# A change to a kernel

A Trainium2 kernel in raw Bass. Each change is traced through the code before it is run; then its result is given, and at the end why.

## The inputs

From the reference program:

~~~python
kernel_name = 'mk_xattn_ffn_d1_seqx_r8_d2ed59'
~~~

The reference program's inputs, by name, type and shape:

~~~text
x: float32 [8, 128, 256]
ctx_2048: float32 [8, 128, 256]
L0_xattn_Wq: float32 [256, 256]
L0_xattn_Wk: float32 [64, 256]
L0_xattn_Wv: float32 [64, 256]
L0_xattn_Wfc: float32 [256, 256]
L0_xattn_bfc: float32 [256]
L0_ffn_Wr: float32 [64, 256]
L0_ffn_router_bias: float32 [64]
L0_ffn_affinity: float32 [64, 4]
L0_ffn_te_W1: float32 [128, 256]
L0_ffn_te_b1: float32 [128]
L0_ffn_te_W2: float32 [4, 128]
L0_ffn_te_b2: float32 [4]
L0_ffn_Wg: float32 [64, 256, 64]
L0_ffn_Wu: float32 [64, 256, 64]
L0_ffn_Wd: float32 [64, 64, 256]
L0_ffn_Sg: float32 [2, 256, 256]
L0_ffn_Su: float32 [2, 256, 256]
L0_ffn_Sd: float32 [2, 256, 256]
~~~

## The kernel

This version passes the check below. Parts that the changes do not touch are left out, as marked.

~~~python
from contextlib import ExitStack
import concourse.bass as bass
# ... lines 3 to 8 stand in the diff
P = 128
B, T, D = 8, 128, 256
NC = D // P
HEADS, GROUPS = 32, 8
J = HEADS // GROUPS
HD = D // HEADS
STRIP = 32
SG = P // STRIP
NG = GROUPS // SG
E, F = 64, 64
TOPK = 4
H_SHARED = 256
N_SHARED = 2
ND = 4
TOK = B * T
HALF = TOK // 2
SHARED_UNITS = N_SHARED * H_SHARED // P
EXPERT_UNITS = E * F // P
UNITS = SHARED_UNITS + EXPERT_UNITS
EPS = 1e-5
# ... lines 29 to 34 stand in the diff
    with ExitStack() as stack:
        def sb(name, shape, dt=F32):
            return stack.enter_context(nc.sbuf_tensor(name, shape, dt))
        def sem(name):
            return stack.enter_context(nc.semaphore(name))
        bank = [stack.enter_context(nc.psum_tensor(f"bank{i}", [P, 512], F32)) for i in range(8)]
        S_ps, ST_ps, O_ps, MA, MB = bank[0:2], bank[2:4], bank[4:6], bank[6], bank[7]
        G_ps, U_ps = bank[0], bank[1]
        ACC = [bank[2:4], bank[4:6]]
        ident = sb("ident", [P, P])
        onesel_raw = sb("onesel_raw", [2 * HEADS, GROUPS * P])
        onesel = sb("onesel", [2 * HEADS, GROUPS * P], F32R)
        jmask = sb("jmask", [2 * HEADS, J])
        inv_t = sb("inv_t", [P, 2])
# ... lines 49 to 51 left out
        wr_n = sb("wr_n", [E, D])
        w1_n = sb("w1_n", [P, D])
        w2_n = sb("w2_n", [ND, P])
        aff_n = sb("aff_n", [E, ND])
        wqT = sb("wqT", [P, NC * D])
# ... lines 57 to 64 stand in the diff
        bfc_b = sb("bfc_b", [P, D])
        b1_c = sb("b1_c", [P, 1])
        b2_b = sb("b2_b", [B, ND])
        rbias_b = sb("rbias_b", [P, E])
# ... lines 69 to 80 stand in the diff
        krep = sb("krep", [P, GROUPS * STRIP], F32R)
        qT = [sb(f"qT{i}", [P, NG * J * T], F32R) for i in range(2)]
        kT = [sb(f"kT{i}", [P, NG * SG * T], F32R) for i in range(2)]
# ... lines 84 to 86 left out
        ml = sb("ml", [P, 2, HEADS, 2], F32R)
        Dm = sb("Dm", [2 * HEADS, J * T], F32R)
        Pr = [sb(f"Pr{g}", [P, J * T]) for g in range(GROUPS)]
        O_sb = [sb(f"O_sb{i}", [P, J * T]) for i in range(NG)]
# ... lines 91 to 97 stand in the diff
        h1T = sb("h1T", [P, B])
        td = sb("td", [B, ND])
        tdm = sb("tdm", [B, 1])
        tds = sb("tds", [B, 1])
        tdr = sb("tdr", [B, 1])
# ... lines 103 to 108 stand in the diff
        rep = sb("rep", [P, B, E + 8])
        sel = sb("sel", [P, B, E])
        lmax = sb("lmax", [P, B])
        ex = sb("ex", [P, B, E])
        z_all = sb("z_all", [P, B])
        z_top = sb("z_top", [P, B])
        cw = sb("cw", [P, B, E])
        cT = sb("cT", [E, TOK])
        raw = [sb(f"raw{i}", [P, 3 * D]) for i in range(2)]
        whi = [sb(f"whi{i}", [P, 3 * D], F32R) for i in range(2)]
        wlo = [sb(f"wlo{i}", [P, 3 * D], F32R) for i in range(2)]
        cb = [sb(f"cb{i}", [P, TOK]) for i in range(2)]
        sil = [sb(f"sil{i}", [P, HALF]) for i in range(2)]
        su = [sb(f"su{i}", [P, HALF]) for i in range(2)]
        hh = [sb(f"hh{i}", [P, HALF]) for i in range(2)]
        hhi = [sb(f"hhi{i}", [P, HALF], F32R) for i in range(2)]
        hlo = [sb(f"hlo{i}", [P, HALF], F32R) for i in range(2)]
        yT = sb("yT", [P, NC, TOK])
        y = sb("y", [P, B * D])
        NW = ["ident", "wq", "wkv", "onesel", "jmask", "wfc", "wr", "w1", "w2", "aff", "bfc", "b1", "b2", "rbias"]
        arrived = {n: sem(f"arrived_{n}") for n in NW}
        x_first, x_rest = sem("x_first"), sem("x_rest")
        ctx_arrived = [sem(f"ctx_arrived{i}") for i in range(2)]
        raw_in = [sem(f"raw_in{i}") for i in range(2)]
        cb_in = [sem(f"cb_in{i}") for i in range(2)]
        c_out = sem("c_out")
        y_out = sem("y_out")
# ... lines 136 to 153 stand in the diff
                return 0 <= k < B
            for n in range(FIRST_N, LOOP[0]):
                body(n, n % 2, has)
# ... lines 157 to 163 left out
        def wait(eng, s, value):
            if isinstance(value, int) and value <= 0:
                return
            eng.wait_ge(s, value)
        block = stack.enter_context(nc.Block())
        @block.sync
        def _(sp):
# ... lines 171 to 215 left out
            with sp.Fori(1, B // 2) as t:
                for i in range(2):
                    sp.wait_ge(pe_T1, 2 * t + i - 1)
                    sp.dma_start(ctx_in[i][:], ctx.rearrange("b p d -> (b p) d")[bass.ds((2 * t + i) * P, P), :])\
                      .then_inc(ctx_arrived[i], 16)
            for u in range(2, SHARED_UNITS):
                sp.wait_ge(g_wlo, u - 1)
                load_unit(u % 2, *shared(u))
# ... lines 224 to 230 stand in the diff
                load_combine(u % 2, u)
            with sp.Fori((SHARED_UNITS + 2) // 2, (UNITS) // 2) as t:
                u = 2 * t
                for i in range(2):
                    sp.wait_ge(g_wlo, u + i - 1)
# ... lines 236 to 290 left out
                u = 2 * t
                for i in range(2):
                    split(i, u + i, 24 * u + 48, True)
# ... lines 294 to 301 stand in the diff
                if has(n + 1):
                    k = n + 1
                    act.wait_ge(pe_QKT, 3 * k + 1)
                    wait(act, pe_ST, 8 * k - 8)
                    if isinstance(k, int) and k < 2:
                        act.wait_ge(g_zero, k + 1)
                    for s in range(SG):
                        last = nc.scalar.activation(
# ... lines 310 to 314 left out
                for g in range(GROUPS):
                    if has(n):
                        act.wait_ge(pe_ST, 8 * n + g + 1)
                        wait(act, pe_PV, 2 * n - 1 + g // SG)
                        nc.scalar.activation(Pr[g][:], ST_ps[g % 2][:], exp, scale=SCALE).then_inc(a_exp, 1)
                    if g == 0 and has(n - 1):
                        evac_O(n - 1, 1)
                    if g == 3 and has(n + 2):
                        k = n + 2
# ... lines 324 to 329 stand in the diff
                        nc.scalar.activation(attnT[:], MB[:, 0:D], copy).then_inc(a_attnT, 1)
                    if g == 5 and has(n + 2):
                        k = n + 2
                        act.wait_ge(pe_PJ, k + 1)
                        wait(act, pe_QKT, 3 * k)
# ... lines 335 to 341 left out
                        nc.scalar.activation(qv[:, :, 0:4:2, :],
                                             MA[:, 0:D].rearrange("p (h a d) -> p h a d", h=HEADS, a=1)
                                             .broadcast_to([P, HEADS, 2, HD]), copy).then_inc(a_qkv, 1)
                    if g == 6 and has(n):
                        evac_O(n, 0)
            def evac_O(k, G):
                act.wait_ge(pe_PV, 2 * k + G + 1)
# ... lines 349 to 362 stand in the diff
                for m in range(2):
                    s = slice(m * D, (m + 1) * D)
                    if pairs:
                        ins = nc.scalar.activation(whi[i][:, s].rearrange("p (c e f) -> p c e f", c=NC, e=2),
                                                   raw[i][:, s].rearrange("p (e c f) -> p c e f", c=NC, e=2), copy)
                    else:
                        ins = nc.scalar.activation(whi[i][:, s], raw[i][:, s], copy)
                ins.then_inc(a_whi, 1)
                wait(act, pe_D, 2 * u - 2)
                nc.scalar.activation(whi[i][:, 2 * D:], raw[i][:, 2 * D:], copy).then_inc(a_whi, 1)
            def silu(v, half):
                act.wait_ge(pe_G, v + 1)
                wait(act, v_su, v - 1)
                nc.scalar.activation(sil[half][:], G_ps[:], ACT.Silu).then_inc(a_sil, 1)
            def hidden_hi(v, half):
# ... lines 378 to 387 stand in the diff
                    silu(v, half)
                    if half == 0:
                        if u + 1 < SHARED_UNITS:
                            weights_hi(1 - u % 2, u + 1, 48 * ((u + 1) // 2 + 1), False)
# ... lines 392 to 401 stand in the diff
                u = 2 * t
                for i in range(2):
# ... lines 404 to 409 left out
            for u in range(UNITS - 2, UNITS):
                for half in range(2):
                    silu(2 * u + half, half)
                    if half == 0 and u + 1 < UNITS:
                        weights_hi(1, u + 1, 24 * (UNITS - 2) + 48, True)
                    hidden_hi(2 * u + half, half)
            act.wait_ge(pe_D, 2 * UNITS)
            for half in range(2):
# ... lines 418 to 461 stand in the diff
                                        AX_X, ALU.max).then_inc(v_max, 1)
            def normalise(k, G):
                src = (MA, MB)[G][:].rearrange("p (j s r) -> p j s r", j=J, s=SG)
                dve.wait_ge(pe_OT, 2 * k + G + 1)
                r = rec[:, G, :].rearrange("p (j s a) -> p j s a", j=J, a=1)
                nc.vector.reciprocal(r, src[:, :, :, HD:HD + 1]).then_inc(v_rec, 1)
                dve.wait_ge(v_rec, 2 * k + G + 1)
                wait(dve, pe_AT, k)
                nc.vector.tensor_tensor(attn[:, G * P:(G + 1) * P].rearrange("p (s j d) -> p j s d", s=SG, j=J),
# ... lines 471 to 476 stand in the diff
                    nc.vector.tensor_copy(qT[1 - odd][:, J * T:], MB[:]).then_inc(v_qT, 1)
# ... lines 478 to 490 stand in the diff
                        kv = krep[:].rearrange("p (g r d) -> p g r d", g=GROUPS, r=4)
                        nc.vector.tensor_tensor(kv[:, :, 2:4, :],
                                                MA[:, D:D + 64].rearrange("p (g a d) -> p g a d", g=GROUPS, a=1)
                                                .broadcast_to([P, GROUPS, 2, HD]), kv[:, :, 0:2, :].bitcast(F32), ALU.subtract)
# ... lines 495 to 507 left out
                if has(n - 1):
# ... lines 509 to 512 left out
                    row = xb_all[:, bass.ds(k * D, D)]
                    nc.vector.tensor_tensor(row, MB[:, 0:D], row, ALU.add).then_inc(v_x2, 1)
                if has(k1):
                    dve.wait_ge(pe_MT, k1 + 1)
                    wait(dve, pe_ST, 8 * k1)
                    if isinstance(k1, int) and k1 == 0:
                        dve.wait_ge(arrived["jmask"], 16)
                    nc.vector.tensor_tensor(Dm[:].rearrange("p (j t) -> p j t", j=J),
# ... lines 521 to 608 stand in the diff
                if n_cb is None:
                    wait(dve, v_hlo, v - 1)
                    nc.vector.tensor_tensor(hh[half][:], U_ps[:], sil[half][:], ALU.mult).then_inc(v_su, 1)
                    dve.wait_ge(v_su, v + 1)
                    nc.vector.engine_nop().then_inc(v_h, 1)
                else:
# ... lines 615 to 617 left out
                    nc.vector.tensor_tensor(hh[half][:], su[half][:], cb[i][:, half * HALF:(half + 1) * HALF],
                                            ALU.mult).then_inc(v_h, 1)
                dve.wait_ge(a_hhi, v + 1)
                nc.vector.tensor_tensor(hlo[half][:], hh[half][:], hhi[half][:].bitcast(F32), ALU.subtract).then_inc(v_hlo, 1)
            for v in range(2 * SHARED_UNITS):
# ... lines 623 to 629 stand in the diff
                    for half in range(2):
                        hidden(2 * (u + i) + half, half, i, 16 * (u - SHARED_UNITS) + 32)
            dve.wait_ge(pe_D, 2 * UNITS)
            for half in range(2):
                nc.vector.tensor_copy(yT[:, 1, half * HALF:(half + 1) * HALF], ACC[half][1][:]).then_inc(v_yT, 1)
# ... lines 635 to 639 left out
        def _(pe):
            mm = nc.tensor.matmul
            def turn(out_, in_):
                k = in_.shape[0]
                return nc.tensor.transpose(out_, in_, ident[0:k, 0:k])
# ... lines 645 to 659 left out
            for c in range(NC):
                last = turn(bank[2][:, NC * P + c * E:NC * P + (c + 1) * E], wr_n[:, c:D:NC])
            last.then_inc(pe_w, 1)
            for n_ in ("w1", "w2", "aff"):
                pe.wait_ge(arrived[n_], 16)
            for c in range(NC):
                turn(bank[3][:, c * P:(c + 1) * P], w1_n[:, c:D:NC])
            turn(bank[3][:, NC * P:NC * P + ND], w2_n[:])
# ... lines 668 to 674 stand in the diff
                def scores_by_query(i):
                    k, G, o = n + 1, i // J, 1 - odd
                    if i == 0:
                        pe.wait_ge(a_kT, k + 1)
                        pe.wait_ge(a_qT, k + 1)
# ... lines 680 to 683 left out
                    if i > 1:
                        pe.wait_ge(v_max, 8 * k + i - 1)
                    mm(S_ps[i % 2][:], qT[o][:, i * T:(i + 1) * T], kT[o][:, G * SG * T:(G + 1) * SG * T],
                       start=True, stop=True).then_inc(pe_S, 1)
                def scores_by_key(g):
# ... lines 689 to 694 stand in the diff
                    mm(ST_ps[g % 2][:], onesel[:, g * P:(g + 1) * P], Dm[:], start=False, stop=True).then_inc(pe_ST, 1)
                def values(k, par, G):
                    pe.wait_ge(g_V, k + 1)
                    pe.wait_ge(a_exp, 8 * k + SG * G + SG)
                    wait(pe, a_O, 2 * k - 1 + G)
                    for s in range(SG):
                        g = SG * G + s
                        last = mm(O_ps[G][rows(s), :], Vw[par][:, g * STRIP:(g + 1) * STRIP], Pr[g][:], start=True, stop=True)
# ... lines 703 to 713 left out
                if has(n + 1):
# ... lines 715 to 717 left out
                    for G in range(NG):
                        last = turn(S_ps[0][:, G * T:(G + 1) * T], krep[:, G * P:(G + 1) * P].bitcast(F32))
# ... lines 720 to 723 left out
                for g in range(GROUPS):
                    if has(n):
                        scores_by_key(g)
                    if g == 0 and has(n + 1):
                        wait(pe, v_x2, n - 1)
                        query_operand(n + 1, 1)
                    if g == 1 and has(n - 1):
                        if has(n + 1):
                            pe.wait_ge(a_qT, n + 2)
                        heads_by_query(n - 1, 0)
                    if g == 2 and has(n - 1):
                        if has(n + 1):
                            pe.wait_ge(v_qT, n + 2)
                        else:
                            pe.wait_ge(v_x2, n - 1)
                        heads_by_query(n - 1, 1)
                    if g == 3 and has(n + 2):
# ... lines 741 to 744 left out
                        elif has(n + 1):
                            pe.wait_ge(v_qT, n + 2)
                        pe.wait_ge(v_xn, k + 1)
                        for c in range(NC):
                            turn(MB[:, c * T:(c + 1) * T], xn[:, c * P:(c + 1) * P])
# ... lines 750 to 755 stand in the diff
                            pe.wait_ge(a_xcT, n + 3)
                        for c in range(NC):
                            last = turn(MB[:, c * T:(c + 1) * T], attn[:, c * P:(c + 1) * P])
                        last.then_inc(pe_AT, 1)
# ... lines 760 to 766 stand in the diff
                        for c in range(NC):
                            mm(MA[:, 0:D], xcT[:, c * T:(c + 1) * T], wqT[:, c * D:(c + 1) * D], start=(c == 0), stop=(c == NC - 1))
                        for c in range(NC):
                            last = mm(MA[:, D:D + P], xcT[:, D + c * T:D + (c + 1) * T], wkvT[:, c * P:(c + 1) * P],
# ... lines 771 to 774 left out
                    if g == 7 and has(n - 1):
                        pe.wait_ge(a_attnT, n)
                        for c in range(NC):
                            last = mm(MB[:, 0:D], attnT[:, c * T:(c + 1) * T], wfcT[:, c * D:(c + 1) * D],
# ... lines 779 to 783 left out
                if has(n + 1):
                    k = n + 1
                    pe.wait_ge(v_ml, k + 1)
                    if isinstance(k, int) and k == 0:
# ... lines 788 to 806 stand in the diff
            def domains_logits():
# ... lines 808 to 827 stand in the diff
                    if b % (B // 2) == B // 2 - 1:
                        last.then_inc(pe_cT, 1)
            def product(out_, w_hi, w_lo, r_hi, r_lo, chunks, first, last_):
                n_ = 3 * len(chunks)
                i = 0
                for c in chunks:
                    for w, r in ((w_hi, r_hi), (w_hi, r_lo), (w_lo, r_hi)):
                        ins = mm(out_, w(c), r(c), start=(first and i == 0), stop=(last_ and i == n_ - 1))
                        i += 1
                return ins
            def gate_up(v, half, i):
                t = slice(half * HALF, (half + 1) * HALF)
                for m, (bank_, free, done) in enumerate(((G_ps, a_sil, pe_G), (U_ps, v_su, pe_U))):
                    wait(pe, free, v)
                    product(bank_[:], lambda c: whi[i][:, m * D + c * P:m * D + (c + 1) * P],
                            lambda c: wlo[i][:, m * D + c * P:m * D + (c + 1) * P],
                            lambda c: x2hi[:, c, t], lambda c: x2lo[:, c, t], range(NC), True, True).then_inc(done, 1)
            def down(v, half, i, first=False, last_=False):
                pe.wait_ge(v_hlo, v + 1)
                for dh in range(NC):
                    ins = product(ACC[half][dh][:], lambda c: whi[i][:, 2 * D + dh * P:2 * D + (dh + 1) * P],
# ... lines 849 to 862 stand in the diff
            def two_units(u, final=False):
                for i in range(2):
# ... lines 865 to 875 left out
            for q in range(4):
                if q >= 2:
                    pe.wait_ge(v_y, q - 1)
                for b in (2 * q, 2 * q + 1):
                    for dh in range(NC):
# ... lines 881 to 889 stand in the diff
def kernel(**inputs):
    import numpy as _np
# ... lines 892 to 896 left out
    rows = _np.arange(2 * HEADS)
# ... lines 898 to 906 left out
~~~

## The check

Each version is built for the chip and then run in the instruction-level simulator with its race detector on. The run must end, and the outputs must be finite and agree with the reference within bounds. A version can fail by a data race, a semaphore race, a deadlock, NaN or inf, wrong values, a read of memory that it has not written, or a refusal by the build. The simulator fills memory that was never written with NaN and refuses most reads of bytes that still belong to an earlier tile. The race detector takes semaphore waits and drains, with what follows from them, as order. Queue order serves between TensorE's matmuls and transposes, except in the row-tile case below; on another engine it does not order a compute instruction's write after an earlier compute instruction's read, whatever the distance. It also counts as data races, when nothing orders them, two engines on one PSUM bank and 32-partition quadrant, reads included; two matmuls from different row tiles of one tiling mode into one bank and quadrant; and two Pool instructions in which different Q7 cores both read or both write the same 16 partitions, the cores being counted from each operand's start partition. A wait on an engine's compute instruction covers its earlier compute instructions. Most reads of SBUF or PSUM bytes last written under another tensor's name are refused, padding included.

## Change 1, to the kernel above

~~~diff
--- before.py
+++ after.py
@@ -3,6 +3,7 @@
 from concourse import mybir
 F32 = mybir.dt.float32
 F32R = mybir.dt.float32r
+I32 = mybir.dt.int32
 ACT = mybir.ActivationFunctionType
 ALU = mybir.AluOpType
 AX_X = mybir.AxisListType.X
@@ -29,6 +30,15 @@
 SCALE = float(HD) ** -0.5
 GUARD = 1e-8
 FAR = 3.0e38
+GATE = ("logits without the domains' share", "domain logits", "their maximum", "domain logits less their maximum",
+        "one over the domains' sum", "half the domain shares", "shares by domain", "shares for every token",
+        "logits", "largest logit", "logits less their maximum", "logits with bias", "eight largest",
+        "four largest and fillers", "four largest struck out", "chosen", "sum of exp", "exp of the chosen",
+        "their sum", "guarded sum", "one over it", "combine weights", "combine weights by expert")
+LN_STEPS = 13
+ROOT_GUESS = float(0x5F375A86)
+def gate_step(name):
+    return GATE.index(name) + 1
 def build(nc, x, ctx, Wq, Wk, Wv, Wfc, bfc, Wr, rbias, aff, W1, b1, W2, b2, Wg, Wu, Wd, Sg, Su, Sd,
           ident_d, onesel_d, jmask_d, out):
     c_dram = nc.dram_tensor("combine_scratch", (E, TOK), F32, kind="Internal").ap()
@@ -57,8 +67,7 @@
         wfcT = sb("wfcT", [P, NC * D])
         wkvT = sb("wkvT", [P, NC * P])
         wrT = sb("wrT", [P, NC * E])
-        wrT_hi = sb("wrT_hi", [P, NC * E], F32R)
-        wrT_lo = sb("wrT_lo", [P, NC * E], F32R)
+        wrT_hl = sb("wrT_hl", [P, NC, 2, E], F32R)
         w1T = sb("w1T", [P, NC * P])
         w2T = sb("w2T", [P, ND])
         affT = sb("affT", [ND, E])
@@ -69,12 +78,11 @@
         x_all = sb("x_all", [P, B * D])
         ctx_in = [sb(f"ctx_in{i}", [P, D]) for i in range(2)]
         xb_all = sb("xb_all", [P, B * D])
-        stats = [sb(f"stats{i}", [P, B * 6]) for i in range(2)]
-        mv = [sb(f"mv{i}", [P, B * 2]) for i in range(2)]
-        var = [sb(f"var{i}", [P, B]) for i in range(2)]
-        std = [sb(f"std{i}", [P, B]) for i in range(2)]
-        rstd = [sb(f"rstd{i}", [P, B]) for i in range(2)]
-        newton = sb("newton", [P, B])
+        stats = sb("stats", [P, 2, 6])
+        mv = sb("mv", [P, 2, 2])
+        var = sb("var", [P, 2])
+        rstd = sb("rstd", [P, 2])
+        newton = sb("newton", [P, 2])
         xn = sb("xn", [P, D])
         xcT = sb("xcT", [P, 2 * D])
         qrep = sb("qrep", [P, HEADS * STRIP], F32R)
@@ -91,7 +99,7 @@
         rec = sb("rec", [P, NG, J * SG])
         attn = sb("attn", [P, D])
         attnT = sb("attnT", [P, D])
-        x2n = [sb(f"x2n{i}", [P, D]) for i in range(2)]
+        x2n = sb("x2n", [P, D])
         x2hi = sb("x2hi", [P, NC, TOK], F32R)
         x2lo = sb("x2lo", [P, NC, TOK], F32R)
         xmT = sb("xmT", [P, NC, B])
@@ -103,6 +111,7 @@
         tdn = sb("tdn", [B, ND])
         tdT = sb("tdT", [ND, B])
         tdb = sb("tdb", [ND, B * T])
+        lg_hi = sb("lg_hi", [P, B, E])
         lg = sb("lg", [P, B, E])
         lb = sb("lb", [P, B, E + 8])
         top = sb("top", [P, B, 8])
@@ -136,18 +145,17 @@
         pe_w = sem("pe_w")
         pe_T1, pe_PJ, pe_QKT, pe_S, pe_MT, pe_ST, pe_PV, pe_OT, pe_AT, pe_FC, pe_XT = (
             sem(f"pe_{n}") for n in ("T1", "PJ", "QKT", "S", "MT", "ST", "PV", "OT", "AT", "FC", "XT"))
-        pe_h1, pe_td, pe_tdT, pe_logits, pe_cT = (sem(f"pe_{n}") for n in ("h1", "td", "tdT", "logits", "cT"))
+        pe_lg, pe_h1, pe_td, pe_tdT, pe_dom, pe_cT = (sem(f"pe_{n}") for n in ("lg", "h1", "td", "tdT", "dom", "cT"))
         pe_G, pe_U, pe_D, pe_Y = (sem(f"pe_{n}") for n in ("G", "U", "D", "Y"))
-        a_w, a_std, a_xcT, a_qkv, a_kT, a_qT, a_exp, a_O, a_attnT, a_x2hi = (
-            sem(f"a_{n}") for n in ("w", "std", "xcT", "qkv", "kT", "qT", "exp", "O", "attnT", "x2hi"))
-        a_h1, a_td, a_ex, a_sil, a_hhi, a_whi, a_yT = (sem(f"a_{n}") for n in ("h1", "td", "ex", "sil", "hhi", "whi", "yT"))
-        (v_w, v_const, v_stat, v_ln, v_ln2, v_xn, v_lo, v_qT, v_max, v_mhi, v_ml, v_D, v_rec, v_norm, v_x2,
-         v_stat2, v_x2n, v_x2lo) = (
-            sem(f"v_{n}") for n in ("w", "const", "stat", "ln", "ln2", "xn", "lo", "qT", "max", "mhi", "ml",
-                                    "D", "rec", "norm", "x2", "stat2", "x2n", "x2lo"))
+        a_w, a_xcT, a_qkv, a_kT, a_qT, a_exp, a_O, a_attnT, a_x2hi = (
+            sem(f"a_{n}") for n in ("w", "xcT", "qkv", "kT", "qT", "exp", "O", "attnT", "x2hi"))
+        a_lg, a_h1, a_td, a_ex, a_sil, a_hhi, a_whi, a_yT = (sem(f"a_{n}") for n in ("lg", "h1", "td", "ex", "sil", "hhi", "whi", "yT"))
+        (v_w, v_const, v_ln, v_xn, v_lo, v_qT, v_max, v_mhi, v_ml, v_D, v_rec, v_norm, v_x2, v_x2n, v_x2lo) = (
+            sem(f"v_{n}") for n in ("w", "const", "ln", "xn", "lo", "qT", "max", "mhi", "ml", "D", "rec", "norm",
+                                    "x2", "x2n", "x2lo"))
         v_gate, v_su, v_h, v_hlo, v_yT, v_y = (sem(f"v_{n}") for n in ("gate", "su", "h", "hlo", "yT", "y"))
         g_const, g_zero, g_xb, g_V, g_wlo = (sem(f"g_{n}") for n in ("const", "zero", "xb", "V", "wlo"))
-        FIRST_N, LAST_N = -2, B
+        FIRST_N, LAST_N = -2, B + 1
         LOOP = (2, 6)
         def iterations(eng, body):
             def has(k):
@@ -224,7 +232,7 @@
             for u in range(SHARED_UNITS, SHARED_UNITS + 2):
                 wait(sp, g_wlo, u - 1)
                 load_unit(u % 2, *experts(u))
-            sp.wait_ge(v_gate, GATE_STEPS)
+            sp.wait_ge(v_gate, gate_step("combine weights by expert"))
             sp.dma_start(c_dram, cT[:]).then_inc(c_out, 16)
             sp.wait_ge(c_out, 16)
             for u in range(SHARED_UNITS, SHARED_UNITS + 2):
@@ -294,8 +302,6 @@
         @block.scalar
         def _(act):
             copy, exp = ACT.Copy, ACT.Exp
-            act.wait_ge(v_ln, 1)
-            nc.scalar.activation(std[0][:], var[0][:], ACT.Sqrt).then_inc(a_std, 1)
             act.wait_ge(pe_w, 2)
             nc.scalar.activation(wfcT[:], bank[1][:], copy).then_inc(a_w, 1)
             def body(n, odd, has):
@@ -324,6 +330,12 @@
                         act.wait_ge(pe_T1, k + 1)
                         wait(act, pe_PJ, k)
                         nc.scalar.activation(xcT[:], MB[:], copy).then_inc(a_xcT, 1)
+                    if g == 4 and has(n - 2):
+                        k = n - 2
+                        act.wait_ge(pe_XT, k + 1)
+                        nc.scalar.activation(xmT[:, :, bass.ds(k, 1)], MA[:, D:D + NC].rearrange("p (c a) -> p c a", a=1), copy)
+                        nc.scalar.activation(x2hi[:, :, bass.ds(k * T, T)], MA[:, 0:D].rearrange("p (c t) -> p c t", c=NC),
+                                             copy).then_inc(a_x2hi, 1)
                     if g == 4 and has(n - 1):
                         act.wait_ge(pe_AT, n)
                         wait(act, pe_FC, n - 1)
@@ -349,14 +361,6 @@
                 wait(act, pe_OT, 2 * k - 1 + G)
                 nc.scalar.activation(O_sb[G][:], O_ps[G][:], copy).then_inc(a_O, 1)
             iterations(act, body)
-            act.wait_ge(v_ln2, 1)
-            nc.scalar.activation(std[1][:], var[1][:], ACT.Sqrt).then_inc(a_std, 1)
-            for k in range(B):
-                m = bank[k % 4]
-                act.wait_ge(pe_XT, k + 1)
-                nc.scalar.activation(xmT[:, :, k:k + 1], m[:, D:D + NC].rearrange("p (c a) -> p c a", a=1), copy)
-                nc.scalar.activation(x2hi[:, :, k * T:(k + 1) * T], m[:, 0:D].rearrange("p (c t) -> p c t", c=NC),
-                                     copy).then_inc(a_x2hi, 1)
             def weights_hi(i, u, n_raw, pairs):
                 act.wait_ge(raw_in[i], n_raw)
                 wait(act, pe_U, 2 * u - 2)
@@ -378,10 +382,14 @@
                 act.wait_ge(v_h, v + 1)
                 wait(act, pe_D, v - 1)
                 nc.scalar.activation(hhi[half][:], hh[half][:], copy).then_inc(a_hhi, 1)
-            weights_hi(0, 0, 48, False)
+            for i in range(2):
+                act.wait_ge(pe_lg, i + 1)
+                nc.scalar.activation(lg_hi[:, i * B // 2:(i + 1) * B // 2, :],
+                                     ACC[1][i][:].rearrange("p (b m e) -> p b m e", b=B // 2, m=2)[:, :, 0, :], copy).then_inc(a_lg, 1)
             act.wait_ge(pe_h1, 1)
             act.wait_ge(arrived["b1"], 16)
             nc.scalar.activation(h1T[:], MA[:, 0:B], ACT.Gelu, bias=b1_c[:, 0:1]).then_inc(a_h1, 1)
+            weights_hi(0, 0, 48, False)
             for u in range(SHARED_UNITS):
                 for half in range(2):
                     v = 2 * u + half
@@ -392,10 +400,10 @@
                         else:
                             weights_hi(0, u + 1, 24 * (u + 1) + 48, True)
                     if v == 1:
-                        act.wait_ge(v_gate, 3)
+                        act.wait_ge(v_gate, gate_step("domain logits less their maximum"))
                         nc.scalar.activation(td[:], td[:], exp, accum_out=tds[:, 0:1]).then_inc(a_td, 1)
-                    if v == 4:
-                        act.wait_ge(v_gate, GATE_EX)
+                    if v == 3:
+                        act.wait_ge(v_gate, gate_step("logits less their maximum"))
                         nc.scalar.activation(ex[:], ex[:], exp).then_inc(a_ex, 1)
                     hidden_hi(v, half)
             with act.Fori((SHARED_UNITS) // 2, (UNITS - 2) // 2) as t:
@@ -418,44 +426,41 @@
                 nc.scalar.activation(yT[:, 0, half * HALF:(half + 1) * HALF], ACC[half][0][:], copy).then_inc(a_yT, 1)
         @block.vector
         def _(dve):
-            nc.vector.memset(td[:], 0.0)
+            nc.vector.memset(mv[:], 1.0).then_inc(v_const, 1)
             dve.wait_ge(pe_w, 1)
             for cG in range(NC * NG):
                 nc.vector.tensor_copy(wqT[:, cG * P:(cG + 1) * P].rearrange("p (j s d) -> p j s d", j=J, s=SG),
                                       bank[0][:, cG * P:(cG + 1) * P].rearrange("p (s j d) -> p j s d", j=J, s=SG))
             dve.wait_ge(pe_w, 3)
             nc.vector.tensor_copy(wkvT[:], bank[2][:, 0:NC * P]).then_inc(v_w, 1)
-            dve.wait_ge(arrived["onesel"], 16)
-            nc.vector.tensor_copy(onesel[:], onesel_raw[:]).then_inc(v_const, 1)
-            def aggregate(i, done):
-                for b in range(B):
-                    last = nc.vector.bn_aggr(mv[i][:, 2 * b:2 * b + 2], stats[i][:, 6 * b:6 * b + 6])
-                last.then_inc(done, 1)
-                dve.wait_ge(done, B + 1)
-            def inverse_deviation(i, done):
-                v = mv[i][:].rearrange("p (b m) -> p b m", m=2)[:, :, 1]
-                nc.vector.tensor_scalar(var[i][:], v, EPS, None, ALU.add).then_inc(done, 1)
-                dve.wait_ge(a_std, i + 1)
-                nc.vector.reciprocal(rstd[i][:], std[i][:]).then_inc(done, 1)
-                dve.wait_ge(done, 2)
-                nc.vector.tensor_tensor(newton[:], rstd[i][:], rstd[i][:], ALU.mult).then_inc(done, 1)
-                dve.wait_ge(done, 3)
-                nc.vector.tensor_tensor(newton[:], newton[:], var[i][:], ALU.mult).then_inc(done, 1)
-                dve.wait_ge(done, 4)
-                nc.vector.tensor_scalar(newton[:], newton[:], -0.5, 1.5, ALU.mult, ALU.add).then_inc(done, 1)
-                dve.wait_ge(done, 5)
-                nc.vector.tensor_tensor(rstd[i][:], rstd[i][:], newton[:], ALU.mult).then_inc(done, 1)
-                dve.wait_ge(done, 6)
-            def layernorm(i, src, k, dst, done):
-                nc.vector.tensor_scalar(dst, src, mv[i][:, bass.ds(2 * k, 1)], rstd[i][:, bass.ds(k, 1)],
-                                        ALU.subtract, ALU.mult).then_inc(done, 1)
-            dve.wait_ge(x_first, 16)
-            dve.wait_ge(x_rest, 16)
-            for b in range(B):
-                nc.vector.bn_stats(stats[0][:, 6 * b:6 * b + 6], x_all[:, b * D:(b + 1) * D]).then_inc(v_stat, 1)
-            dve.wait_ge(v_stat, B)
-            aggregate(0, v_stat)
-            inverse_deviation(0, v_ln)
+            dve.wait_ge(v_const, 1)
+            def deviations(n, has):
+                done = [LN_STEPS * (n - FIRST_N)]
+                def step(ins):
+                    done[0] = done[0] + 1
+                    ins.then_inc(v_ln, 1)
+                    dve.wait_ge(v_ln, done[0])
+                sides = [(i, k, rows) for i, k, rows in ((0, n + 2, x_all), (1, n - 2, xb_all)) if has(k)]
+                for i, k, rows in sides:
+                    if i == 1:
+                        dve.wait_ge(v_x2, k + 1)
+                    elif isinstance(k, int) and k < 2:
+                        dve.wait_ge((x_first, x_rest)[k], 16)
+                    last = nc.vector.bn_stats(stats[:, i, :], rows[:, bass.ds(k * D, D)])
+                step(last)
+                for i, k, rows in sides:
+                    last = nc.vector.bn_aggr(mv[:, i, :], stats[:, i, :])
+                step(last)
+                step(nc.vector.tensor_scalar(var[:], mv[:, :, 1], EPS, None, ALU.add))
+                step(nc.vector.tensor_scalar(rstd[:].bitcast(I32), var[:].bitcast(I32), -0.5, ROOT_GUESS, ALU.mult, ALU.add))
+                for _ in range(3):
+                    step(nc.vector.scalar_tensor_tensor(out=newton[:], in0=rstd[:], scalar=-0.5, in1=rstd[:],
+                                                        op0=ALU.mult, op1=ALU.mult))
+                    step(nc.vector.tensor_tensor(newton[:], newton[:], var[:], ALU.mult))
+                    step(nc.vector.scalar_tensor_tensor(out=rstd[:], in0=newton[:], scalar=1.5, in1=rstd[:],
+                                                        op0=ALU.add, op1=ALU.mult))
+            def layernorm(i, src, dst, done):
+                nc.vector.tensor_scalar(dst, src, mv[:, i, 0:1], rstd[:, i:i + 1], ALU.subtract, ALU.mult).then_inc(done, 1)
             def maximum(k, par, g):
                 dve.wait_ge(pe_S, 8 * k + g + 1)
                 nc.vector.tensor_reduce(mx[par][:, J * g:J * g + J], S_ps[g % 2][:].rearrange("p (j t) -> p j t", j=J),
@@ -471,6 +476,7 @@
                                         src[:, :, :, 0:HD], r.broadcast_to([P, J, SG, HD]), ALU.mult).then_inc(v_norm, 1)
             def body(n, odd, has):
                 k1 = n + 1
+                deviations(n, has)
                 if has(k1):
                     dve.wait_ge(pe_QKT, 3 * k1 + 3)
                     wait(dve, pe_ST, 8 * k1 - 8)
@@ -478,13 +484,22 @@
                 if has(n + 2):
                     k = n + 2
                     wait(dve, pe_T1, k)
-                    layernorm(0, x_all[:, bass.ds(k * D, D)], k, xn[:], v_xn)
+                    layernorm(0, x_all[:, bass.ds(k * D, D)], xn[:], v_xn)
+                if has(n - 2):
+                    k = n - 2
+                    wait(dve, pe_XT, k)
+                    layernorm(1, xb_all[:, bass.ds(k * D, D)], x2n[:], v_x2n)
                 for g in range(GROUPS):
                     if has(k1):
                         for i in SCORES_AT[g]:
                             maximum(k1, 1 - odd, i)
                     if g in (1, 2) and has(n - 1):
                         normalise(n - 1, g - 1)
+                    if g == 4 and has(n - 2):
+                        k = n - 2
+                        dve.wait_ge(a_x2hi, k + 1)
+                        nc.vector.tensor_tensor(x2lo[:, :, bass.ds(k * T, T)], MA[:, 0:D].rearrange("p (c t) -> p c t", c=NC),
+                                                x2hi[:, :, bass.ds(k * T, T)].bitcast(F32), ALU.subtract).then_inc(v_x2lo, 1)
                     if g == 5 and has(n + 2):
                         k = n + 2
                         dve.wait_ge(a_qkv, k + 1)
@@ -521,88 +536,84 @@
                                             S_ps[1][0:2 * HEADS, 0:T].rearrange("p (a t) -> p a t", a=1).broadcast_to([2 * HEADS, J, T]),
                                             jmask[:].rearrange("p (j a) -> p j a", a=1).broadcast_to([2 * HEADS, J, T]),
                                             ALU.mult).then_inc(v_D, 1)
-                if has(n - 1):
-                    dve.wait_ge(v_x2, n)
-                    nc.vector.bn_stats(stats[1][:, bass.ds(6 * (n - 1), 6)], row).then_inc(v_stat2, 1)
                 if isinstance(n, int) and n == -2:
+                    dve.wait_ge(arrived["onesel"], 16)
+                    nc.vector.tensor_copy(onesel[:], onesel_raw[:]).then_inc(v_const, 1)
                     nc.vector.tensor_copy(wrT[:], bank[2][:, NC * P:NC * P + NC * E]).then_inc(v_w, 1)
                     dve.wait_ge(v_w, 2)
-                    nc.vector.tensor_copy(wrT_hi[:], wrT[:]).then_inc(v_w, 1)
+                    w = wrT[:].rearrange("p (c e) -> p c e", c=NC)
+                    nc.vector.tensor_copy(wrT_hl[:, :, 0, :], w).then_inc(v_w, 1)
                     dve.wait_ge(v_w, 3)
-                    nc.vector.tensor_tensor(wrT_lo[:], wrT[:], wrT_hi[:].bitcast(F32), ALU.subtract).then_inc(v_w, 1)
+                    nc.vector.tensor_tensor(wrT_hl[:, :, 1, :], w, wrT_hl[:, :, 0, :].bitcast(F32), ALU.subtract).then_inc(v_w, 1)
                     dve.wait_ge(pe_w, 4)
                     nc.vector.tensor_copy(w1T[:], bank[3][:, 0:NC * P])
                     nc.vector.tensor_copy(w2T[:], bank[3][:, NC * P:NC * P + ND])
                     nc.vector.tensor_copy(affT[:], bank[3][0:ND, NC * P + 64:NC * P + 64 + E]).then_inc(v_w, 1)
             iterations(dve, body)
-            dve.wait_ge(v_stat2, B)
-            aggregate(1, v_stat2)
-            inverse_deviation(1, v_ln2)
-            def x2_low(k):
-                dve.wait_ge(a_x2hi, k + 1)
-                t = slice(k * T, (k + 1) * T)
-                nc.vector.tensor_tensor(x2lo[:, :, t], bank[k % 4][:, 0:D].rearrange("p (c t) -> p c t", c=NC),
-                                        x2hi[:, :, t].bitcast(F32), ALU.subtract).then_inc(v_x2lo, 1)
-            for k in range(B):
-                wait(dve, pe_XT, k - 1)
-                layernorm(1, xb_all[:, k * D:(k + 1) * D], k, x2n[k % 2][:], v_x2n)
-                if k >= 1:
-                    x2_low(k - 1)
-            x2_low(B - 1)
-            steps = [0]
-            def step(ins):
-                steps[0] += 1
+            steps = []
+            def step(name, ins):
+                steps.append(name)
                 ins.then_inc(v_gate, 1)
-                dve.wait_ge(v_gate, steps[0])
+                dve.wait_ge(v_gate, gate_step(name))
+            def logits_sum():
+                for i in range(2):
+                    b = slice(i * B // 2, (i + 1) * B // 2)
+                    dve.wait_ge(a_lg, i + 1)
+                    last = nc.vector.tensor_tensor(lg[:, b, :], ACC[1][i][:].rearrange("p (b m e) -> p b m e", b=B // 2, m=2)[:, :, 1, :],
+                                                   lg_hi[:, b, :], ALU.add)
+                step("logits without the domains' share", last)
             def domains_in():
                 dve.wait_ge(pe_td, 1)
                 dve.wait_ge(arrived["b2"], 16)
-                step(nc.vector.tensor_tensor(td[:], MB[0:B, 0:ND], b2_b[:], ALU.add))
-                step(nc.vector.tensor_reduce(tdm[:], td[:], AX_X, ALU.max))
-                step(nc.vector.tensor_scalar(td[:], td[:], tdm[:, 0:1], None, ALU.subtract))
+                step("domain logits", nc.vector.tensor_tensor(td[:], MB[0:B, 0:ND], b2_b[:], ALU.add))
+                step("their maximum", nc.vector.tensor_reduce(tdm[:], td[:], AX_X, ALU.max))
+                step("domain logits less their maximum", nc.vector.tensor_scalar(td[:], td[:], tdm[:, 0:1], None, ALU.subtract))
             def domains_out():
                 dve.wait_ge(a_td, 1)
-                step(nc.vector.reciprocal(tdr[:], tds[:]))
-                step(nc.vector.tensor_scalar(tdn[:], td[:], tdr[:, 0:1], 0.5, ALU.mult, ALU.mult))
+                step("one over the domains' sum", nc.vector.reciprocal(tdr[:], tds[:]))
+                step("half the domain shares", nc.vector.tensor_scalar(tdn[:], td[:], tdr[:, 0:1], 0.5, ALU.mult, ALU.mult))
             def domains_spread():
                 dve.wait_ge(pe_tdT, 1)
-                step(nc.vector.tensor_copy(tdT[:], MA[0:ND, 0:B]))
-                step(nc.vector.tensor_copy(tdb[:].rearrange("p (b t) -> p b t", b=B),
-                                           tdT[:].rearrange("p (b a) -> p b a", a=1).broadcast_to([ND, B, T])))
+                step("shares by domain", nc.vector.tensor_copy(tdT[:], MA[0:ND, 0:B]))
+                step("shares for every token", nc.vector.tensor_copy(
+                    tdb[:].rearrange("p (b t) -> p b t", b=B), tdT[:].rearrange("p (b a) -> p b a", a=1).broadcast_to([ND, B, T])))
+            def logits_whole():
+                dve.wait_ge(pe_dom, 1)
+                dve.wait_ge(arrived["rbias"], 16)
+                step("logits", nc.vector.tensor_tensor(lg[:], MB[:].rearrange("p (b e) -> p b e", b=B), lg[:], ALU.add))
+                step("largest logit", nc.vector.tensor_reduce(lmax[:], lg[:], AX_X, ALU.max))
+                step("logits less their maximum", nc.vector.tensor_tensor(
+                    ex[:], lg[:], lmax[:].rearrange("p (b a) -> p b a", a=1).broadcast_to([P, B, E]), ALU.subtract))
             def top_experts():
-                dve.wait_ge(pe_logits, 1)
-                dve.wait_ge(arrived["rbias"], 16)
-                src = MB[:].rearrange("p (b e) -> p b e", b=B)
                 dve.wait_ge(g_const, 5)
-                nc.vector.tensor_copy(lg[:], src)
-                step(nc.vector.tensor_tensor(lb[:, :, 0:E], src,
-                                             rbias_b[:].rearrange("p (a e) -> p a e", a=1).broadcast_to([P, B, E]), ALU.add))
-                step(nc.vector.tensor_reduce(lmax[:], lg[:], AX_X, ALU.max))
-                step(nc.vector.tensor_tensor(ex[:], lg[:], lmax[:].rearrange("p (b a) -> p b a", a=1).broadcast_to([P, B, E]),
-                                             ALU.subtract))
+                step("logits with bias", nc.vector.tensor_tensor(
+                    lb[:, :, 0:E], lg[:], rbias_b[:].rearrange("p (a e) -> p a e", a=1).broadcast_to([P, B, E]), ALU.add))
                 for b in range(B):
                     ins = nc.vector.max(top[:, b, :], lb[:, b, 0:E])
-                step(ins)
-                step(nc.vector.memset(top[:, :, TOPK:8], FAR))
+                step("eight largest", ins)
+                step("four largest and fillers", nc.vector.memset(top[:, :, TOPK:8], FAR))
                 for b in range(B):
                     ins = nc.vector.match_replace(rep[:, b, :], top[:, b, :], lb[:, b, :], -FAR)
-                step(ins)
-                step(nc.vector.tensor_tensor(sel[:], rep[:, :, 0:E], lb[:, :, 0:E], ALU.not_equal))
+                step("four largest struck out", ins)
+                step("chosen", nc.vector.tensor_tensor(sel[:], rep[:, :, 0:E], lb[:, :, 0:E], ALU.not_equal))
             def combine():
                 dve.wait_ge(a_ex, 1)
-                step(nc.vector.tensor_reduce(z_all[:], ex[:], AX_X, ALU.add))
-                step(nc.vector.tensor_tensor(ex[:], ex[:], sel[:], ALU.mult))
-                step(nc.vector.tensor_reduce(z_top[:], ex[:], AX_X, ALU.add))
-                step(nc.vector.scalar_tensor_tensor(out=z_all[:], in0=z_all[:], scalar=GUARD, in1=z_top[:],
-                                                    op0=ALU.mult, op1=ALU.add))
-                step(nc.vector.reciprocal(z_top[:], z_all[:]))
-                step(nc.vector.tensor_tensor(cw[:], ex[:], z_top[:].rearrange("p (b a) -> p b a", a=1).broadcast_to([P, B, E]),
-                                             ALU.mult))
+                step("sum of exp", nc.vector.tensor_reduce(z_all[:], ex[:], AX_X, ALU.add))
+                step("exp of the chosen", nc.vector.tensor_tensor(ex[:], ex[:], sel[:], ALU.mult))
+                step("their sum", nc.vector.tensor_reduce(z_top[:], ex[:], AX_X, ALU.add))
+                step("guarded sum", nc.vector.scalar_tensor_tensor(out=z_all[:], in0=z_all[:], scalar=GUARD, in1=z_top[:],
+                                                                   op0=ALU.mult, op1=ALU.add))
+                step("one over it", nc.vector.reciprocal(z_top[:], z_all[:]))
+                step("combine weights", nc.vector.tensor_tensor(
+                    cw[:], ex[:], z_top[:].rearrange("p (b a) -> p b a", a=1).broadcast_to([P, B, E]), ALU.mult))
             def combine_by_expert():
                 for i, m in enumerate((MA, MB)):
                     dve.wait_ge(pe_cT, i + 1)
-                    step(nc.vector.tensor_copy(cT[:, i * HALF:(i + 1) * HALF], m[0:E, :]))
-            gate = {0: domains_in, 1: domains_out, 2: domains_spread, 3: top_experts, 4: combine, 6: combine_by_expert}
+                    last = nc.vector.tensor_copy(cT[:, i * HALF:(i + 1) * HALF], m[0:E, :])
+                step("combine weights by expert", last)
+            logits_sum()
+            gate = {0: domains_in, 1: domains_out, 2: domains_spread, 3: logits_whole, 4: top_experts, 5: combine,
+                    6: combine_by_expert}
             def hidden(v, half, i, n_cb):
                 dve.wait_ge(pe_U, v + 1)
                 dve.wait_ge(a_sil, v + 1)
@@ -623,7 +634,7 @@
                 if v in gate:
                     gate[v]()
                 hidden(v, v % 2, 0, None)
-            assert steps[0] == GATE_STEPS, steps
+            assert tuple(steps) == GATE, steps
             with dve.Fori((SHARED_UNITS) // 2, (UNITS) // 2) as t:
                 u = 2 * t
                 for i in range(2):
@@ -668,7 +679,6 @@
             turn(bank[3][0:ND, NC * P + 64:NC * P + 64 + E], aff_n[:]).then_inc(pe_w, 1)
             pe.wait_ge(v_w, 1)
             pe.wait_ge(a_w, 1)
-            pe.wait_ge(v_const, 1)
             def rows(s):
                 return slice(s * STRIP, (s + 1) * STRIP)
             def body(n, odd, has):
@@ -689,6 +699,8 @@
                     G = g // SG
                     if g == 0:
                         pe.wait_ge(v_D, n + 1)
+                        if isinstance(n, int) and n == 0:
+                            pe.wait_ge(v_const, 2)
                     wait(pe, a_exp, 8 * n + g - 1)
                     mm(ST_ps[g % 2][:], kT[odd][:, g * T:(g + 1) * T], qT[odd][:, G * J * T:(G + 1) * J * T],
                        start=True, stop=False)
@@ -750,6 +762,18 @@
                         for c in range(NC):
                             last = turn(MB[:, D + c * T:D + (c + 1) * T], ctx_in[odd][:, c * P:(c + 1) * P])
                         last.then_inc(pe_T1, 1)
+                    if g == 4 and has(n - 2):
+                        k = n - 2
+                        pe.wait_ge(v_x2n, k + 1)
+                        if isinstance(k, int) and k == 0:
+                            pe.wait_ge(g_const, 4)
+                        if has(n - 1):
+                            pe.wait_ge(v_norm, 2 * (n - 1) + 1)
+                        for c in range(NC):
+                            turn(MA[:, c * T:(c + 1) * T], x2n[:, c:D:NC])
+                        for c in range(NC):
+                            last = mm(MA[:, D + c:D + c + 1], x2n[:, c:D:NC], inv_t[:, 0:1], start=True, stop=True)
+                        last.then_inc(pe_XT, 1)
                     if g == 4 and has(n - 1):
                         pe.wait_ge(v_norm, 2 * n)
                         if has(n + 2):
@@ -760,7 +784,9 @@
                     if g == 5 and has(n + 2):
                         k = n + 2
                         pe.wait_ge(a_xcT, k + 1)
-                        if has(n - 1):
+                        if has(n - 2):
+                            pe.wait_ge(v_x2lo, n - 1)
+                        elif has(n - 1):
                             pe.wait_ge(v_norm, 2 * (n - 1) + 1)
                         elif has(n + 1):
                             pe.wait_ge(a_qT, n + 2)
@@ -788,19 +814,18 @@
                         pe.wait_ge(g_const, 3)
                     turn(S_ps[1][:, 0:T], ml[:].rearrange("p z h a -> p (z h a)").bitcast(F32)).then_inc(pe_MT, 1)
             iterations(pe, body)
-            for k in range(B):
-                m = bank[k % 4]
-                pe.wait_ge(v_x2n, k + 1)
-                pe.wait_ge(g_const, 4)
-                wait(pe, v_x2lo, k - 3)
-                for c in range(NC):
-                    turn(m[:, c * T:(c + 1) * T], x2n[k % 2][:, c:D:NC])
-                for c in range(NC):
-                    last = mm(m[:, D + c:D + c + 1], x2n[k % 2][:, c:D:NC], inv_t[:, 0:1], start=True, stop=True)
-                last.then_inc(pe_XT, 1)
-            def domains_hidden():
+            def logits():
                 pe.wait_ge(v_x2lo, B)
                 pe.wait_ge(v_w, 5)
+                for b in range(B):
+                    o = ACC[1][b // (B // 2)][:, (b % (B // 2)) * 2 * E:(b % (B // 2) + 1) * 2 * E]
+                    parts = [(c, xs) for c in range(NC) for xs in (x2hi, x2lo)]
+                    for i, (c, xs) in enumerate(parts):
+                        last = mm(o, xs[:, c, b * T:(b + 1) * T], wrT_hl[:, c].rearrange("p m e -> p (m e)"),
+                                  start=(i == 0), stop=(i == len(parts) - 1))
+                    if b % (B // 2) == B // 2 - 1:
+                        last.then_inc(pe_lg, 1)
+            def domains_hidden():
                 for c in range(NC):
                     last = mm(MA[:, 0:B], w1T[:, c * P:(c + 1) * P], xmT[:, c, :], start=(c == 0), stop=(c == NC - 1))
                 last.then_inc(pe_h1, 1)
@@ -808,20 +833,15 @@
                 pe.wait_ge(a_h1, 1)
                 mm(MB[0:B, 0:ND], h1T[:], w2T[:], start=True, stop=True).then_inc(pe_td, 1)
             def domains_turn():
-                pe.wait_ge(v_gate, 5)
+                pe.wait_ge(v_gate, gate_step("half the domain shares"))
                 turn(MA[0:ND, 0:B], tdn[:]).then_inc(pe_tdT, 1)
-            def logits():
-                pe.wait_ge(v_gate, 7)
+            def domains_share():
+                pe.wait_ge(v_gate, gate_step("shares for every token"))
                 for b in range(B):
-                    o = MB[:, b * E:(b + 1) * E]
-                    t = slice(b * T, (b + 1) * T)
-                    parts = [(c, xs, ws) for c in range(NC) for xs in (x2hi, x2lo) for ws in (wrT_hi, wrT_lo)]
-                    for i, (c, xs, ws) in enumerate(parts):
-                        mm(o, xs[:, c, t], ws[:, c * E:(c + 1) * E], start=(i == 0), stop=False)
-                    last = mm(o, tdb[:, t], affT[:], start=False, stop=True)
-                last.then_inc(pe_logits, 1)
+                    last = mm(MB[:, b * E:(b + 1) * E], tdb[:, b * T:(b + 1) * T], affT[:], start=True, stop=True)
+                last.then_inc(pe_dom, 1)
             def combine_turn():
-                pe.wait_ge(v_gate, GATE_CW)
+                pe.wait_ge(v_gate, gate_step("combine weights"))
                 for b in range(B):
                     m = (MA, MB)[b // (B // 2)]
                     last = turn(m[0:E, (b % (B // 2)) * T:(b % (B // 2) + 1) * T], cw[:, b, :])
@@ -849,14 +869,17 @@
                                   lambda c: wlo[i][:, 2 * D + dh * P:2 * D + (dh + 1) * P],
                                   lambda c: hhi[half][:], lambda c: hlo[half][:], range(1), first, last_)
                 ins.then_inc(pe_D, 1)
+            logits()
             domains_hidden()
-            gate = {0: domains_logits, 1: domains_turn, 2: logits, 5: combine_turn}
+            gate = {0: domains_logits, 1: domains_turn, 2: domains_share, 5: combine_turn}
             for v in range(2 * SHARED_UNITS):
                 u, half = divmod(v, 2)
                 if half == 0:
                     pe.wait_ge(g_wlo, u + 1)
                 gate_up(v, half, u % 2)
                 if v >= 1:
+                    if v == 2:
+                        pe.wait_ge(v_gate, gate_step("logits without the domains' share"))
                     down(v - 1, 1 - half, (v - 1) // 2 % 2, first=(v - 1 < 2))
                 if v in gate:
                     gate[v]()
@@ -881,9 +904,6 @@
                         last = turn(bank[q % 2][:, (b % 2) * D + dh * P:(b % 2) * D + (dh + 1) * P],
                                     yT[:, dh, b * T:(b + 1) * T])
                 last.then_inc(pe_Y, 1)
-GATE_EX = 10
-GATE_CW = 20
-GATE_STEPS = 22
 _INS = ["x", "ctx_2048", "L0_xattn_Wq", "L0_xattn_Wk", "L0_xattn_Wv", "L0_xattn_Wfc", "L0_xattn_bfc", "L0_ffn_Wr",
         "L0_ffn_router_bias", "L0_ffn_affinity", "L0_ffn_te_W1", "L0_ffn_te_b1", "L0_ffn_te_W2", "L0_ffn_te_b2",
         "L0_ffn_Wg", "L0_ffn_Wu", "L0_ffn_Wd", "L0_ffn_Sg", "L0_ffn_Su", "L0_ffn_Sd"]
~~~

### Trace

1. The diff, in order:
   - `I32`, `GATE` (23 names), `LN_STEPS = 13`, `ROOT_GUESS`: new constants. `wrT_hl` merges two weight tensors.
   - `stats`, `mv`, `var`, `rstd`, `newton` shrink to two sides. `x2n` becomes one buffer. `lg_hi`, `pe_lg`, `pe_dom`, `a_lg` appear.
   - `LAST_N` becomes 9.
   - ScalarE: both Sqrt blocks and the tail go. At g == 4, `xmT` and `x2hi` are read from `MA`. `lg_hi` evacuates `ACC[1]`. `weights_hi(0, 0, ...)` moves.
   - VectorE: `deviations`, a second layernorm, `x2lo` at g == 4, the `onesel` copy moved, named gate steps.
   - TensorE: x2n transposes into `MA` at g == 4, new waits at g == 5, `logits`, `domains_share`, a wait before `down(1)`.

2. Count of `v_ln`. Each call makes 1 + 1 + 1 + 1 + 3·3 = 13 steps, and its base is `LN_STEPS * (n - FIRST_N)`: 0 at n = -2, 52 at n = 2, 143 at n = 9. Side 0 exists for n = -2..5 and side 1 for n = 2..9, so `last` always exists and no iteration is skipped. The wait values match the running count.

3. Is any of the small statistics read unwritten or overwritten early? `memset(mv[:], 1.0).then_inc(v_const, 1)` and `dve.wait_ge(v_const, 1)` supply the absent side. The write of `mv` at n comes after a wait on that trip's `bn_stats`, which is queued after the previous layernorms. A wait covers earlier instructions of the engine, so the layernorm reads are finished.

4. Root by bit pattern. For var near 1 the integer is 1065353216, so the guess is 1597463174 - 532676608 = 1064786566, about 0.966. The Trainium skill's VectorE page says integers are converted to fp32, which costs some low bits of the guess. Three Newton steps `(1.5 - 0.5·v·y²)·y` remove that error. The result is below 2^31.

5. Inputs of `bn_stats`. Rows 0 and 1 wait on `x_first` and `x_rest`. Side 1 waits `v_x2` at k + 1, which the previous trip raises. `x2n` is rewritten after `wait(dve, pe_XT, k)`, so the earlier transposes are over. `onesel` is waited for by `v_const` 2 before its first product at n = 0.

6. Gate and tail. The step names run in `GATE` order: 1; 2–4; 5–6; 7–8; 9–11; 12–16; 17–22; 23. ScalarE at v = 1 needs step 4, made at VectorE's v = 0. At v = 3 it needs step 11, made before `hidden(3)`. TensorE needs 6 at v = 1, 8 at v = 2, and 22 at v = 5. No cycle appears. `ACC[1]` is first rewritten by `down(1)` at v = 2, after step 1, which follows both `lg_hi` copies. `logits()` starts after `v_x2lo` 8, which follows all ScalarE evacuations of `O_ps`.

7. `MA` now has a new tenant every trip. Its writers on TensorE include `heads_by_query(n - 1, 0)` at g == 1, the x2n transposes at g == 4, and the projections at g == 5. The readers of the new tenant are ScalarE (`a_x2hi`) and then VectorE (`v_x2lo`). At n = 3: heads of 2 at g == 1, XT(1) after `v_norm` 5, then projection of 5 after `v_x2lo` 2. Those handovers are closed.

8. Is the handover back to `heads_by_query` closed in a middle trip? The projection waited for `v_x2lo`, and TensorE order carries that on to the next g == 1. Closed while has(n + 2) held in the preceding trip, so through n = 6.

9. At n = 7 the preceding trip had no projection, since has(8) is false. `x2lo(4)` read `MA` on VectorE in trip 6. In trip 7, `scores_by_key(7)` at g == 0 runs `pe.wait_ge(v_D, n + 1)` = 8. That `Dm` product is queued on VectorE in trip 6 after its g == 4, so it covers `x2lo(4)`. Closed.

10. At n = 8, the tenant left from trip 7 is XT(5), read by `x2hi(5)` and `x2lo(5)`. Trip 7 has no projection, as has(9) is false. TensorE's printed waits after XT(5) in trip 7 are `v_norm` 14 and `a_attnT` 7. `v_norm` 14 is `normalise(6, 1)` at VectorE's g == 2, before `x2lo(5)`. The scores and `values` waits concern `a_exp`, `g_V` and `a_O`.

11. Trip 8 on TensorE: has(8) is false, so g == 0 has no `scores_by_key` and no `v_D` wait. has(9) is false, so `query_operand` and `if has(n + 1): pe.wait_ge(a_qT, n + 2)` are skipped. Then `heads_by_query(7, 0)` writes `MA`. VectorE's first later increment after `x2lo(5)` is `v_x2` 7, and TensorE waits on it only at g == 2, `pe.wait_ge(v_x2, n - 1)`, after the heads are issued.

12. Can ScalarE carry the order? `evac_O(7, 0)` at g == 6 of trip 7 follows `x2hi(5)`, so a wait on it covers the ScalarE read. ScalarE's waits in trip 7 are on `pe_*` counts and none is on `v_x2lo`; nothing printed makes it follow `x2lo(5)`. The body of `heads_by_query` lies in left-out lines that the diff does not change. Before this change `MA` had no VectorE reader this late, the previous heads being covered by `v_norm` 14, so `v_x2lo` gave no reason for a wait there.

13. Trip 9: XT(7) skips the `v_norm` wait, yet `v_x2n` 8 is raised by VectorE after `x2lo(6)`, which waited `a_x2hi` 7. Closed. `domains_hidden` writes `MA` after `v_x2lo` 8. Closed.

14. Weighing: arithmetic, counts, gate order and memory provenance close. The open place is `MA` at n = 8, where TensorE's transposes of `O_sb` for k = 7 and VectorE's subtraction for k = 5 lie in the same bank with no printed wait between them. The Trainium skill's PSUM page lets one bank and quadrant serve only one engine at a time. The forecast is a data race there; the unseen waits of `heads_by_query` are the one remaining uncertainty.

Verdict before the run: it fails with a data race (chance of passing: 20 in 100).

### Result

The version failed with a data race.

~~~text
PsumBankConflict: PSUM bank conflict (core 0): PE WRITE(bank6) and the earlier DVE READ(bank6) both use PSUM bank 6, partitions 0-31, and nothing orders them: the earlier instruction is DVE instruction #317 and engine PE is only synchronized with DVE instructions through #316.
Prior Instruction I-1634 : DVE TensorTensor wait:S[a_x2hi]>=6 out=[dt.float32r@x2lo_set+640:[[2048, 128], [1024, 2], [1, 128]]] in=[dt.float32@bank6_set:[[512, 128], [1, 256]], dt.float32@x2hi_set+640:[[2048, 128], [1024, 2], [1, 128]]] op=AluOpType.subtract  update:S[v_x2lo]++1
Current Instruction I-2658 :  PE Matmult wait:S[a_O]>=15 out=[dt.float32@bank6_set:[[512, 128], [1, 128]]] in=[dt.float32@ident_set:[[128, 128], [1, 128]], dt.float32@O_sb0_set:[[512, 128], [1, 128]]] start_tensor_calc=True stop_tensor_calc=True is_transpose=True tile_size=(128, 128) tile_position=(0, 0) 
~~~

## Trying a fix

Steps 10 and 11 found this fault. The PE write to bank6 with `a_O` >= 15 is `heads_by_query(7, 0)`; DVE #317, with `a_x2hi` >= 6, is `x2lo(5)`. PE reaches only #316. A repair can supply `v_x2lo` 6 before those heads, in the branch without `has(n + 1)`.

~~~diff
--- before.py
+++ after.py
@@ -743,4 +743,6 @@
                         if has(n + 1):
                             pe.wait_ge(a_qT, n + 2)
+                        else:
+                            pe.wait_ge(v_x2lo, n - 2)
                         heads_by_query(n - 1, 0)
                     if g == 2 and has(n - 1):
~~~

The new branch runs only at n = 7 and n = 8 and waits for 5 and 6, the counts raised by `x2lo(4)` and `x2lo(5)` one trip earlier. Those depend only on work TensorE issued before, so no cycle arises. Trip 9 and the tail are covered by `v_x2n` 8 and `v_x2lo` 8. No memory is added. The remaining risk is a second fault hidden so far, in the tail or in the bit-pattern root. Chance of passing: 77 in 100.

The patched version passed the check.

The run confirms that the new wait orders the heads after the VectorE read, and it shows no further fault; the patched version was not run on a chip. The patch cures the fault and keeps the whole change. At n = 8 the wait for 6 is needed. At n = 7 the wait for 5 adds no order, since `v_D` 8 already covers `x2lo(4)`.

## Why change 1 failed

Two engines on one PSUM bank and quadrant need an order between them, reads included; the rule comes from the check and from the Trainium skill's PSUM page. Before the change the late trips had no `x2lo` in the loop: the last VectorE reader of `MA` was `normalise`, covered by `v_norm`, and the `x2n` transposes came after the loop with `wait(pe, v_x2lo, k - 3)`.

On a chip, overlap would raise `PSUM_COLLISION` and spoil reads, by the PSUM page; whether timing brings it about is not run.

The trace in hindsight. The forecast before the first run was right, and by the right cause. Steps 10 and 11 decided it, with `v_x2` 7 waited on only at g == 2.

Step 12 left open the left-out body of `heads_by_query`; the message reports that nothing there orders the write after the VectorE read, which settles that doubt. Step 4's root by bit pattern stays in the patched version, which agreed with the reference in the simulator; on a chip it is not run. Step 13's closure of trip 9 holds: `v_x2n` 8 follows `x2lo(6)`, and no wait was added there.

To carry over. When a change moves work into a software-pipelined loop and gives a shared PSUM bank a new reader, trace the last trips, where the `has(...)` guards drop the stages whose waits had ordered the bank's next writer after that reader.
